# A change to a kernel

A Trainium2 kernel in raw Bass. Each change is traced through the code before it is run; then its result is given, and at the end why.

## The inputs

From the reference program:

~~~python
kernel_name = 'mk_macaron_d1_jaxref_r8_b7d470'
_drawn_inputs = setup_inputs
def setup_inputs(seed: int=0):
    np.random.seed(seed)
    _w = jnp.asarray
    def _L0_attn_setup():
        import jax, jax.numpy as jnp
        import numpy as np
        B, T, C = (4, 512, 128)
        H = 16
        D = C // H
        W_SCALE = 0.02
        key = jax.random.key(seed)
        ks = jax.random.split(key, 9)
        inp = {'x': jax.random.normal(ks[0], (B, T, C), dtype=jnp.float32)}
        for i, nm in enumerate(['q', 'k', 'v', 'o']):
            inp[f'W{nm}'] = jax.random.normal(ks[1 + i], (C, C), dtype=jnp.float32) * W_SCALE
            inp[f'b{nm}'] = jnp.zeros((C,), dtype=jnp.float32)
        return inp
    _L0_attn_in = _L0_attn_setup()
    def _L0_ffn_setup():
        import jax, jax.numpy as jnp
        import numpy as np
        E = 8
        K = 2
        CAP_FACTOR = 1.0
        key = jax.random.key(seed)
        k0, k1, k2, k3 = jax.random.split(key, 4)
        B, S, M, H = (4, 256, 128, 512)
        x = jax.random.normal(k0, (B, S, M), jnp.float32)
        wg = jax.random.normal(k1, (M, E), jnp.float32) * 0.02
        w1 = jax.random.normal(k2, (E, M, H), jnp.float32) * 0.02
        b1 = jnp.zeros((E, H), jnp.float32)
        w2 = jax.random.normal(k3, (E, H, M), jnp.float32) * 0.02
        b2 = jnp.zeros((E, M), jnp.float32)
        return {'x': x, 'wg': wg, 'w1': w1, 'b1': b1, 'w2': w2, 'b2': b2}
    _L0_ffn_in = _L0_ffn_setup()
    _d = {'L0_attn_x': _L0_attn_in['x'], 'L0_attn_Wq': _L0_attn_in['Wq'], 'L0_attn_bq': _L0_attn_in['bq'], 'L0_attn_Wk': _L0_attn_in['Wk'], 'L0_attn_bk': _L0_attn_in['bk'], 'L0_attn_Wv': _L0_attn_in['Wv'], 'L0_attn_bv': _L0_attn_in['bv'], 'L0_attn_Wo': _L0_attn_in['Wo'], 'L0_attn_bo': _L0_attn_in['bo'], 'L0_ffn_wg': _L0_ffn_in['wg'], 'L0_ffn_w1': _L0_ffn_in['w1'], 'L0_ffn_b1': _L0_ffn_in['b1'], 'L0_ffn_w2': _L0_ffn_in['w2'], 'L0_ffn_b2': _L0_ffn_in['b2']}
    _x0 = _d['L0_attn_x']
    _d['L0_attn_x'] = jax.random.normal(jax.random.fold_in(jax.random.key(seed), 1), (8, 512, 128), dtype=_x0.dtype)
    del _x0
    return _d
def setup_inputs(seed=0):
    import zlib
    import numpy as np
    out = dict(_drawn_inputs(seed))
    spreads = {'L0_attn_bq': (0.0, 2.0),
     'L0_attn_bk': (0.0, 2.0),
     'L0_attn_bv': (0.0, 0.369),
     'L0_attn_bo': (0.0, 0.1),
     'L0_ffn_b1': (0.0, 0.381),
     'L0_ffn_b2': (0.0, 0.1)}
    factors = {'L0_attn_Wq': 37.826, 'L0_attn_Wk': 23.844, 'L0_attn_Wv': 8.0}
    for name, (base, spread) in spreads.items():
        noise = np.random.default_rng([zlib.crc32(name.encode()), seed]).standard_normal(out[name].shape)
        drawn = base * np.exp(spread * noise) if base else spread * noise
        out[name] = jnp.asarray(drawn.astype(out[name].dtype))
    for name, factor in factors.items():
        out[name] = (out[name] * factor).astype(out[name].dtype)
    return out
~~~

## The kernel

This version passes the check below. Parts that the changes do not touch are left out, as marked.

~~~python
import concourse.bass as bass
from concourse import mybir
from contextlib import ExitStack
F32 = mybir.dt.float32
F32R = mybir.dt.float32r
BF16 = mybir.dt.bfloat16
F16 = mybir.dt.float16
I32 = mybir.dt.int32
ALU = mybir.AluOpType
ACT = mybir.ActivationFunctionType
AX = mybir.AxisListType.X
P = 128
NB, SEQ, C = 8, 512, 128
N = NB * SEQ
NT = N // P
GT = SEQ // P
NG = NT // GT
E, K, H = 8, 2, 512
HC = H // P
LD = 11
TOKEN0 = N // 2
EARLY = (NG // 2, NG // 2)
XB = 4
XW = C + K
XG = 8
YG = 4
AHEAD = 5
CAP = K * N // E
NCH = CAP // P
NSB = E * CAP // 512
HEADS, HD = 16, 8
EPS = 1e-5
FAR = -3e38
RSQRT_SEED = 1597463007.0
NEG_EIGHTH_SEED = RSQRT_SEED - 3 * 2.0 ** 23 - 2.0 ** 31
class Chain:
    def __init__(self, eng, sem):
        self.eng, self.sem, self.n = eng, sem, 0
    def add(self, ins):
        ins.then_inc(self.sem, 1)
        self.n += 1
    def wait(self, n=None):
        self.eng.wait_ge(self.sem, self.n if n is None else n)
    def then(self, ins):
        self.add(ins)
        self.wait()
def finish(steps):
    for _ in steps:
        pass
def macaron(nc, x_in, Wq, bq, Wk, bk, Wv, bv, Wo, bo, wg, w1, b1, w2, b2, out):
    ctx = ExitStack()
    with ctx:
        def sb(name, shape, dt=F32):
            return ctx.enter_context(nc.sbuf_tensor(name, shape, dt))
        def scoped(stage, name, shape, dt=F32):
            return stage.enter_context(nc.sbuf_tensor(name, shape, dt))
        def sem(name):
            return ctx.enter_context(nc.semaphore(name))
        def sems(name, n):
            return [sem(f"{name}{i}") for i in range(n)]
        xf = x_in.rearrange("b s c -> (b s) c")
        of = out.rearrange("b s c -> (b s) c")
        xn_dram = nc.dram_tensor("xn_dram", (N, C), F32, kind="Internal").ap()
        y_dram = nc.dram_tensor("y_dram", (E * CAP, C), F32, kind="Internal").ap()
        xw_dram = nc.dram_tensor("xw_dram", (N, XW), F32, kind="Internal").ap()
        acc_dram = nc.dram_tensor("acc_dram", (N + P, C), F32, kind="Internal").ap()
        def rows(dram, at, tiles=GT):
            return dram[bass.ds(at, tiles * P), :].rearrange("(t p) c -> p t c", p=P)
        ident = sb("ident", [P, P])
        tri = sb("tri", [P, P], BF16)
        ones_bf = sb("ones_bf", [P, P], BF16)
        iota_lo = sb("iota_lo", [P, P])
        iota16 = sb("iota16", [P, P], F16)
        prefer = sb("prefer", [P, E])
        iota_hi = sb("iota_hi", [P, NCH])
        expert_base = sb("expert_base", [P, E])
        token_id = sb("token_id", [P, NT])
        carry = sb("carry", [P, E, K * NT])
        head_mask = sb("head_mask", [P, HEADS])
        block_mask = sb("block_mask", [P, P])
        ones_row = sb("ones_row", [2, P])
        ones2 = sb("ones2", [2, P], F32R)
        part01 = sb("part01", [2, 2])
        wg_sb = sb("wg_sb", [P, E])
        WT = sb("WT", [P, 4, C])
        bcol = sb("bcol", [P, E * (HC + 1) + 1])
        nbq = sb("nbq", [P, 1])
        bq1 = sb("bq1", [P, 1])
        brow = sb("brow", [2, 3, C])
        bhi = sb("bhi", [2, 3, C], F32R)
        blo = sb("blo", [2, 3, C], F32R)
        bsum = sb("bsum", [2, 3, C])
        bpair = sb("bpair", [2, 3, C], F32R)
        wres = sb("wres", [P, E, 4, H], F32R)
        x_sb = sb("x_sb", [P, NT, C])
        stats = sb("stats", [P, NT, 6])
        mean = sb("mean", [P, NT])
# ... lines 98 to 101 left out
        slot = sb("slot", [P, K, NT], I32)
        gidx = sb("gidx", [P, E * NCH], I32)
        at = sb("at", [P, K * NT])
        base = sb("base", [P, K * NT])
        valid = sb("valid", [P, K * NT])
        slotf = sb("slotf", [P, K * NT])
        gap = sb("gap", [P, NT])
        e2 = sb("exp_gap_sb", [P, NT])
        total = sb("total", [P, NT])
        taken = sb("taken", [P, E, K])
        first_choice = sb("first_choice", [P, E * NCH])
        filled = sb("filled", [P, E * NCH])
        no_token = sb("no_token", [P, 1])
        targetf = sb("targetf", [P, E * NCH])
        target = sb("target", [P, E * NCH], I32)
        psum = ctx.enter_context(nc.psum_tensor("psum", [P, 8, 512], F32))
        bank = [psum[:, i] for i in range(8)]
        keys_values = psum[:, 2:4].rearrange("p b (t w c) -> p (b t) w c", t=2, w=2)
        answers = psum[:, 4:6].rearrange("p b (t c) -> p (b t) c", t=2)
        consts = sem("consts")
        const_chain = sem("const_chain")
        small_in = sems("small_in", 3)
        x_arrived = sems("x_arrived", 4)
        exp_raw_in = sems("exp_raw_in", E)
        exp_hi = sem("exp_hi")
        exp_lo = sem("exp_lo")
# ... lines 128 to 136 left out
        logits_done = sem("logits_done")
        xn_stored = sems("xn_stored", XB)
        gap_done = sem("gap_done")
        exp_gap = sem("exp_gap")
# ... lines 141 to 145 left out
        inverse_done = sem("inverse_done")
        gathered = sems("gathered", 4)
        xT_ready = sem("xT_ready")
        xh_ready = sem("xh_ready")
        xl_ready = sem("xl_ready")
        h_ready = sems("h_ready", HC)
        hf_ready = sems("hf_ready", HC)
        hh_ready = sems("hh_ready", HC)
        hl_ready = sems("hl_ready", HC)
        yT_ready = sem("yT_ready")
        ytr_ready = sem("ytr_ready")
        y_ready = sem("y_ready")
        y_stored = sems("y_stored", 2)
        yg_in = [sems(f"yg{k}_in", 4) for k in range(K)]
        yg_used = sems("yg_used", 2)
        xw_ready = sem("xw_ready")
        xw_stored = sem("xw_stored")
        acc_begun = sem("acc_begun")
        slot_rows_in = sems("slot_rows_in", XG)
        slot_gates = sem("slot_gates")
        targets_known = sem("targets_known")
        scattered = sems("scattered", YG)
        out_stored = sems("out_stored", 2)
        def row_scalars(ch, dve, t0, t1, others=iter(())):
            ts = slice(t0, t1)
            st, v, half, y, a = stats[:, ts], *(nw[:, q, ts] for q in range(4))
            def then(ins):
                ch.add(ins)
                done = ch.n
                next(others, None)
                ch.wait(done)
            ch.wait()
            ch.add(dve.tensor_tensor(a, st[:, :, 1], st[:, :, 4], ALU.subtract))
            ch.add(dve.tensor_tensor(y, st[:, :, 2], st[:, :, 5], ALU.add))
            then(dve.tensor_tensor(half, st[:, :, 1], st[:, :, 4], ALU.add))
            ch.add(dve.tensor_tensor(a, a, a, ALU.mult))
            then(dve.tensor_scalar(mean[:, ts], half, 0.5, None, ALU.mult))
            then(dve.scalar_tensor_tensor(a, a, C / 4, y, ALU.mult, ALU.add))
            then(dve.tensor_scalar(a, a, 1.0 / C, None, ALU.mult))
            ch.add(dve.tensor_scalar(v, a, EPS, None, ALU.add))
            then(dve.tensor_scalar(half, a, -0.5, -0.5 * EPS, ALU.mult, ALU.add))
            then(dve.tensor_scalar(y.bitcast(I32), v.bitcast(I32), -0.5, RSQRT_SEED, ALU.mult, ALU.add))
            for turn in range(3):
                then(dve.tensor_tensor(a, y, y, ALU.mult))
                then(dve.tensor_tensor(a, a, half, ALU.mult))
                then(dve.scalar_tensor_tensor(rstd[:, ts] if turn == 2 else y, a, 1.5, y, ALU.add, ALU.mult))
            dve.scalar_tensor_tensor(nmr[:, ts], mean[:, ts], -1.0, rstd[:, ts], ALU.mult, ALU.mult).then_inc(rstd_done, 1)
        def row_statistics(ch, dve, groups):
            for g in groups:
                dve.wait_ge(x_arrived[g % 4], 16 * (g // 4 + 1))
                for t in range(GT * g, GT * g + GT):
                    ch.add(dve.bn_stats(stats[:, t], x_sb[:, t]))
                    yield
        NBIAS = E * HC + E + 1
        def turn_bank(g):
            return bank[0] if g % 2 == 0 else bank[1]
        def transpose_weights(pe):
            pe.wait_ge(small_in[0], 64)
            for j in range(4):
                nc.tensor.transpose(bank[7][:, j * P:(j + 1) * P], wraw[:, j], ident[:])
            pe.wait_ge(small_in[1], 16 * 6)
            nc.tensor.transpose(bank[1][:, 0:NBIAS], brows[:], ident[0:NBIAS, 0:NBIAS]).then_inc(WT_ps, 1)
        PARTS = (0, NG // 2, NG)
        def logit_bank(g):
            return bank[2] if g < PARTS[1] else bank[6]
        def bias_pairs(dve, ch):
            dve.wait_ge(small_in[1], 16 * 6)
            ch.then(dve.tensor_copy(bhi[:], brow[:]))
            ch.add(dve.tensor_tensor(blo[:], brow[:], bhi[:].bitcast(F32), ALU.subtract))
            ch.then(dve.tensor_scalar(bsum[:], bhi[:].bitcast(F32), part01[:, 0:1], None, ALU.mult))
            ch.then(dve.scalar_tensor_tensor(bpair[:], blo[:].bitcast(F32), part01[:, 1:2], bsum[:], ALU.mult, ALU.add))
        class Route:
            def __init__(self, f, stage):
                self.f = f
                new = lambda name, shape, dt=F32: scoped(stage, f"{name}_{f}", shape, dt)
# ... lines 221 to 231 left out
                self.hif = new("hif", [P, K * NT])
                self.hi_oh = new("hi_oh", [P, K * NT, NCH])
                self.hi_tok = new("hi_tok", [P, K * NT, E * NCH], F16)
                self.lo = new("lo", [P, K * NT, P], F16)
                self.away = new("away", [P, 2, 16 - LD, P])
                self.xb = XB if f == 0 else NG
                self.xns = new("xns", [P, self.xb, GT, C if f == 0 else XW])
                self.xnT = new("xnT", [P, 2, SEQ])
            def sync(self, sp):
                for g in range(NG):
                    sp.wait_ge(norm_dve, g + 1)
                    sp.wait_ge(norm_act, g + 1)
                    sp.dma_start(rows(xn_dram, g * SEQ), self.xns[:, g % XB]).then_inc(xn_stored[g % XB], 16)
                for u in range(XB):
                    sp.wait_ge(xn_stored[u], 16 * NG // XB)
            def sync_wide(self, sp):
                for g in range(NG):
                    sp.dma_start(rows(acc_dram, g * SEQ), x_sb[:, GT * g:GT * g + GT]).then_inc(acc_begun, 16)
                sp.dma_start(acc_dram[N:N + P, :], x_sb[:, 0]).then_inc(acc_begun, 16)
                sp.wait_ge(norm_dve, 2 * NG)
                sp.wait_ge(norm_act, 2 * NG)
                sp.wait_ge(xw_ready, 2)
                for g in range(NG):
                    sp.dma_start(rows(xw_dram, g * SEQ), self.xns[:, g]).then_inc(xw_stored, 16)
                sp.wait_ge(xw_stored, 16 * NG)
                sp.wait_ge(acc_begun, 16 * (NG + 1))
            def buffer_free(self, eng, g):
                if self.f == 0 and g >= XB:
                    eng.wait_ge(xn_stored[g % XB], 16 * (g // XB))
                    eng.wait_ge(turned, g - XB + 1)
            def scalar_norm(self, act):
                f = self.f
                def norm(g):
                    act.wait_ge(rstd_done, 2 * f + (1 if g < EARLY[f] else 2))
                    self.buffer_free(act, g)
                    t = GT * g + GT - 1
                    nc.scalar.activation(self.xns[:, g % self.xb, GT - 1, 0:C], x_sb[:, t], ACT.Identity,
                                         bias=nmr[:, t:t + 1], scale=rstd[:, t:t + 1]).then_inc(norm_act, 1)
                def xnT_out(g):
                    act.wait_ge(turned, NG * f + g + 1)
                    if g >= 2:
                        act.wait_ge(logits_done, NG * f + g - 1)
                    nc.scalar.copy(self.xnT[:, g % 2], turn_bank(g)[:]).then_inc(xnT_ready, 1)
# ... lines 275 to 280 left out
            def scalar_gate(self, act):
                act.wait_ge(gap_done, self.f + 1)
                nc.scalar.activation(e2[:], gap[:], ACT.Exp).then_inc(exp_gap, 1)
            def tensor(self, pe):
# ... lines 285 to 293 left out
                def logits(g):
                    pe.wait_ge(xnT_ready, NG * f + g + 1)
                    for t in range(GT):
                        at_e = (GT * g + t) * E
                        last = nc.tensor.matmul(logit_bank(g)[:, at_e:at_e + E], self.xnT[:, g % 2, t * P:(t + 1) * P], wg_sb[:], start=True, stop=True)
                    last.then_inc(logits_done, 1)
# ... lines 300 to 310 left out
                for q in range(4):
                    Q = 4 * f + q
# ... lines 313 to 321 left out
            def expert_columns(self, dve, q):
                js = slice(16 * q, 16 * q + 16)
                dve.tensor_tensor(self.hi_tok[:, js].rearrange("p j (e h) -> p j e h", e=E),
                                  self.chosen_token[:, js].unsqueeze(3).to_broadcast([P, 16, E, NCH]),
                                  self.hi_oh[:, js].unsqueeze(2).to_broadcast([P, 16, E, NCH]), ALU.mult).then_inc(hi_ready, 1)
            def low_rows(self, dve, q):
                for j in range(16 * q, 16 * q + LD):
                    last = dve.tensor_scalar(self.lo[:, j], iota16[:], self.lof[:, j:j + 1], None, ALU.is_equal)
                last.then_inc(lo_ready, 1)
# ... lines 331 to 339 left out
            def top2(self, dve, ch, part):
# ... lines 341 to 346 left out
                for k in range(K):
# ... lines 348 to 354 left out
                    if k == 0:
                        ch.then(dve.scalar_tensor_tensor(L, oh[0], FAR, logits, ALU.mult, ALU.add))
            def vector(self, dve, ch):
                f = self.f
                def normed(groups):
                    for g in groups:
                        self.buffer_free(dve, g)
                        for t in range(GT * g, GT * g + GT - 1):
                            last = dve.tensor_scalar(self.xns[:, g % self.xb, t % GT, 0:C], x_sb[:, t], mean[:, t:t + 1], rstd[:, t:t + 1], ALU.subtract, ALU.mult)
                            if t == GT * g + GT - 2:
                                last.then_inc(norm_dve, 1)
                            yield
                early = normed(range(EARLY[f]))
                row_scalars(ch, dve, GT * EARLY[f], NT, early)
                finish(early)
                finish(normed(range(EARLY[f], NG)))
                if f == 0:
                    dve.wait_ge(consts, 1)
                for part in range(len(PARTS) - 1):
                    dve.wait_ge(logits_done, NG * f + PARTS[part + 1])
                    self.top2(dve, ch, part)
                choice, pos, cum = self.choice, self.pos, self.cum
                dve.tensor_tensor(gap[:], self.m2[:], self.m[:], ALU.subtract).then_inc(gap_done, 1)
                ch.add(dve.memset(cum[:, 0, 0:1], 0.0))
                ch.add(dve.tensor_tensor(pos[:], choice[:], expert_base[:].unsqueeze(1).to_broadcast([P, K * NT, E]), ALU.mult))
                for k in range(K):
                    ks = slice(k * NT, (k + 1) * NT)
                    ch.add(dve.tensor_tensor(self.chosen_token[:, ks], choice[:, ks], token_id[:].unsqueeze(2).to_broadcast([P, NT, E]), ALU.mult))
                ch.wait()
                if f == 0:
                    ch.add(dve.tensor_reduce(base[:], pos[:], AX, ALU.add))
                else:
                    self.row_gates(dve, ch)
                dve.wait_ge(counts_done, f + 1)
                fl = lambda a: a.rearrange("p e j -> p (e j)")
                ch.then(dve.tensor_tensor_scan(fl(cum[:])[:, 1:], bank[4][:, 0:E * K * NT - 1], fl(carry[:])[:, 1:], 0.0, ALU.add, ALU.mult))
                ch.then(dve.scalar_tensor_tensor(fl(cum[:]), bank[3], -1.0, fl(cum[:]), ALU.add, ALU.add))
                ch.then(dve.tensor_tensor(pos[:], cum[:].rearrange("p e j -> p j e"), choice[:], ALU.mult))
                ch.then(dve.tensor_reduce(at[:], pos[:], AX, ALU.add))
                ch.then(dve.tensor_copy(self.at_i[:], at[:]))
                ch.then(dve.tensor_scalar(self.at_i[:], self.at_i[:], P - 1, None, ALU.bitwise_and))
                dve.tensor_copy(self.lof[:], self.at_i[:]).then_inc(slots_known, 1)
                dve.wait_ge(slots_known, f + 1)
                ch.add(dve.tensor_tensor(self.hif[:], at[:], self.lof[:], ALU.subtract))
                hif_known = ch.n
                self.low_rows(dve, 0)
                ch.wait(hif_known)
                ch.then(dve.tensor_tensor(self.hi_oh[:], self.hif[:].unsqueeze(2).to_broadcast([P, K * NT, NCH]),
                                          iota_hi[:].unsqueeze(1).to_broadcast([P, K * NT, NCH]), ALU.is_equal))
                self.expert_columns(dve, 0)
                for q in range(1, 4):
                    self.low_rows(dve, q)
                    self.expert_columns(dve, q)
                if f == 1:
                    ch.then(dve.tensor_reduce(taken[:], bank[4].rearrange("p (e k t) -> p e k t", e=E, k=K), AX, ALU.add))
                dve.wait_ge(inverse_done, f + 1)
                ch.then(dve.tensor_scalar(gidx[:], bank[5][:, 0:E * NCH], float(TOKEN0), None, ALU.add))
            def row_gates(self, dve, ch):
                column = lambda k: self.xns[:, :, :, C + k]
                by_row = lambda a: a.rearrange("p (g t) -> p g t", t=GT)
                dve.wait_ge(exp_gap, self.f + 1)
                ch.then(dve.tensor_scalar(total[:], e2[:], 1.0, None, ALU.add))
                ch.then(dve.reciprocal(gap[:], total[:]))
                dve.tensor_scalar(column(0), by_row(gap[:]), 0.5, None, ALU.mult).then_inc(xw_ready, 1)
                dve.scalar_tensor_tensor(column(1), by_row(gap[:]), 0.5, by_row(e2[:]), ALU.mult, ALU.mult).then_inc(xw_ready, 1)
            @staticmethod
            def slot_targets(dve, ch):
                ch.then(dve.tensor_tensor(taken[:, :, 1], taken[:, :, 0], taken[:, :, 1], ALU.add))
                ch.then(dve.tensor_scalar(taken[:], taken[:], -float(TOKEN0), None, ALU.add))
                at_slot = token_id[:, 0:NCH].unsqueeze(1).to_broadcast([P, E, NCH])
                by_slot = lambda a: a[:].rearrange("p (e h) -> p e h", e=E)
                ch.add(dve.tensor_tensor(by_slot(first_choice), at_slot, taken[:, :, 0:1].to_broadcast([P, E, NCH]), ALU.is_lt))
                ch.add(dve.tensor_tensor(by_slot(filled), at_slot, taken[:, :, 1:2].to_broadcast([P, E, NCH]), ALU.is_lt))
                ch.then(dve.tensor_scalar(no_token[:], token_id[:, 0:1], -1.0, -float(TOKEN0 + N), ALU.mult, ALU.add))
                ch.then(dve.tensor_scalar(targetf[:], gidx[:], no_token[:], None, ALU.add))
                ch.then(dve.tensor_tensor(targetf[:], targetf[:], filled[:], ALU.mult))
                dve.tensor_scalar(target[:], targetf[:], no_token[:], None, ALU.subtract).then_inc(targets_known, 1)
            @staticmethod
            def slots_and_gates(dve, ch, f):
                bias_pairs(dve, ch)
                ch.then(dve.tensor_scalar(valid[:], at[:], float(CAP), None, ALU.is_lt))
                ch.then(dve.tensor_tensor(slotf[:], at[:], valid[:], ALU.mult))
                ch.then(dve.tensor_tensor(slot[:].rearrange("p k t -> p (k t)"), slotf[:], base[:], ALU.add))
                dve.wait_ge(exp_gap, f + 1)
                vk = lambda k: valid[:, k * NT:(k + 1) * NT]
                ch.then(dve.tensor_scalar(total[:], e2[:], 1.0, None, ALU.add))
                ch.then(dve.reciprocal(gap[:], total[:]))
                ch.add(dve.scalar_tensor_tensor(gate[:, 0], gap[:], 0.5, vk(0), ALU.mult, ALU.mult))
                ch.then(dve.tensor_tensor(e2[:], e2[:], gap[:], ALU.mult))
                ch.then(dve.scalar_tensor_tensor(gate[:, 1], e2[:], 0.5, vk(1), ALU.mult, ALU.mult))
        class Experts:
            def __init__(self, f, stage):
                self.f, self.b = f, NSB * f
                new = lambda name, shape, dt=F32: scoped(stage, f"{name}_{f}", shape, dt)
                self.xg = new("xg", [P, 4, GT, C] if f == 0 else [P, XG, GT, XW])
                self.xh = new("xh", [P, 2, 512], F32R)
                self.xl = new("xl", [P, 2, 512], F32R)
                self.hf = new("hf", [P, HC, 512])
                self.hh = new("hh", [P, 2, HC, 512], F32R)
                self.hl = new("hl", [P, 2, HC, 512], F32R)
                self.yT = new("yT", [P, 512])
                self.y_sb = new("y_sb", [P, 2 if f == 0 else YG, GT, C])
                if f == 1:
                    self.gs = new("gs", [P, YG, GT])
                    self.dg = new("dg", [P, 2, GT])
            STEPS = NSB + 2
            def sync(self, sp):
                for s in range(2, self.STEPS):
                    sp.wait_ge(y_ready, self.b + s - 1)
                    sp.dma_start(rows(y_dram, (s - 2) * 512), self.y_sb[:, s % 2]).then_inc(y_stored[s % 2], 16)
                for u in range(2):
                    sp.wait_ge(y_stored[u], 16 * NSB // 2 * (self.f + 1))
            def gather_and_scatter(self, gp):
                def gather(s):
                    if s >= XG:
                        gp.wait_ge(xT_ready, NSB + s - XG + 1)
                        gp.wait_ge(slot_gates, s - XG + 1)
                    for t in range(GT):
                        j = GT * s + t
                        gp.indirect_dma_start(out=self.xg[:, s % XG, t], out_offset=None, in_=xw_dram,
                                              in_offset=bass.IndirectOffsetOnAxis(ap=gidx[:, j:j + 1], axis=0)).then_inc(slot_rows_in[s % XG], 16)
                def scatter(s):
                    if s == 0:
                        gp.wait_ge(targets_known, 1)
                    elif s % 2 == 0:
                        for before in (s - 2, s - 1):
                            gp.wait_ge(scattered[before % YG], 64 * (before // YG + 1))
                    gp.wait_ge(y_ready, NSB + s + 1)
                    for t in range(GT):
                        j = GT * s + t
                        gp.indirect_dma_start(out=acc_dram, out_offset=bass.IndirectOffsetOnAxis(ap=target[:, j:j + 1], axis=0),
                                              in_=self.y_sb[:, s % YG, t], in_offset=None, compute_op=ALU.add).then_inc(scattered[s % YG], 16)
                for s in range(AHEAD):
                    gather(s)
                for s in range(NSB):
                    scatter(s)
                    if s + AHEAD < NSB:
                        gather(s + AHEAD)
            def gpsimd(self, gp):
                for s in range(NSB):
                    S = self.b + s
                    if s >= 2:
                        gp.wait_ge(xT_ready, S - 1)
                    for t in range(GT):
                        j = GT * s + t
                        gp.indirect_dma_start(out=self.xg[:, s % 4, t], out_offset=None, in_=xn_dram,
                                              in_offset=bass.IndirectOffsetOnAxis(ap=gidx[:, j:j + 1], axis=0)).then_inc(gathered[s % 4], 16)
            def tensor(self, pe):
                b = self.b
# ... lines 504 to 555 left out
            def scalar(self, act):
                b = self.b
                def high(s):
                    act.wait_ge(xT_ready, b + s + 1)
                    nc.scalar.copy(self.xh[:, s % 2], bank[0][:]).then_inc(xh_ready, 1)
# ... lines 561 to 577 left out
                for s in range(self.STEPS):
                    if s >= 2:
                        y_out(s - 2)
                    for c in range(HC):
                        if s < NSB:
                            hidden(s, c)
                        if c == 0 and s + 1 < NSB:
                            high(s + 1)
            def vector(self, dve, ch):
                b = self.b
                def weights_low(e):
                    dve.tensor_tensor(wres[:, e, 2:4], wexp_raw[:, e], wres[:, e, 0:2].bitcast(F32), ALU.subtract).then_inc(exp_lo, 1)
                def low(s):
                    dve.wait_ge(xh_ready, b + s + 1)
                    dve.tensor_tensor(self.xl[:, s % 2], bank[0][:], self.xh[:, s % 2].bitcast(F32), ALU.subtract).then_inc(xl_ready, 1)
                def h_high(s, c):
                    dve.wait_ge(hf_ready[c], b + s + 1)
                    dve.tensor_copy(self.hh[:, s % 2, c], self.hf[:, c]).then_inc(hh_ready[c], 1)
                def h_low(s, c):
                    if c < HC - 1:
                        dve.wait_ge(hh_ready[c], b + s + 1)
                    else:
                        dve.wait_ge(hf_ready[c], b + s + 1)
                    dve.tensor_tensor(self.hl[:, s % 2, c], self.hf[:, c], self.hh[:, s % 2, c].bitcast(F32), ALU.subtract).then_inc(hl_ready[c], 1)
                def gates_of(s):
                    one, other = (self.xg[:, s % XG, :, C + k] for k in range(K))
                    ch.then(dve.tensor_tensor(self.dg[:, 0], one, other, ALU.subtract))
                    ch.then(dve.tensor_tensor(self.dg[:, 1], self.dg[:, 0], first_choice[:, GT * s:GT * s + GT], ALU.mult))
                    dve.tensor_tensor(self.gs[:, s % YG], self.dg[:, 1], other, ALU.add).then_inc(slot_gates, 1)
                def gated_rows(s):
                    dve.wait_ge(ytr_ready, b + s + 1)
                    dve.wait_ge(slot_gates, s + 1)
                    if s >= YG:
                        dve.wait_ge(scattered[s % YG], 64 * (s // YG))
                    for t in range(GT):
                        last = dve.tensor_scalar(self.y_sb[:, s % YG, t], bank[6][:, t * P:(t + 1) * P], self.gs[:, s % YG, t:t + 1], None, ALU.mult)
                    last.then_inc(y_ready, 1)
                def y_rows(s):
                    u = s % 2
                    dve.wait_ge(ytr_ready, b + s + 1)
                    if b + s >= 2:
                        dve.wait_ge(y_stored[u], 16 * ((b + s) // 2))
                    dve.tensor_copy(self.y_sb[:, u].rearrange("p t c -> p (t c)"), bank[6][:]).then_inc(y_ready, 1)
                if b == 0:
                    for e in range(E // 2):
# ... lines 623 to 677 left out
        YB = 4
        class Gather:
            def __init__(self, stage, f):
                self.f = f
                self.yg = scoped(stage, f"yg_{f}", [P, YB, K, GT, C])
            def gpsimd(self, gp):
                f = self.f
                for n in range(NG):
                    G = NG * f + n
                    for k in range(K):
                        if f == 0 and n >= 1:
                            gp.wait_ge(yg_used[k], G)
                        for t in range(GT):
                            gp.indirect_dma_start(out=self.yg[:, n % YB, k, t], out_offset=None, in_=y_dram,
                                                  in_offset=bass.IndirectOffsetOnAxis(ap=slot[:, k, GT * n + t:GT * n + t + 1], axis=0)).then_inc(yg_in[k][n % YB], 16)
        class Attention:
            STEPS = NG + 2
            def __init__(self, stage, gather):
                new = lambda name, shape: scoped(stage, name, shape)
                self.yg = gather.yg
# ... lines 698 to 720 left out
                def q(n):
                    pe.wait_ge(anT_ready, n + 1)
                    if n >= 1:
                        pe.wait_ge(qT_ready, n)
                    nc.tensor.matmul(bank[1][:], WT[:, 0], self.anT[:, n % 2], start=True, stop=True).then_inc(q_ready, 1)
# ... lines 726 to 746 left out
                def query(n):
                    pe.wait_ge(kv_masked, 2 * n + 2)
                    pe.wait_ge(qT_ready, n + 1)
                    for t in range(GT):
                        last = nc.tensor.matmul(answers[:, t, 0:C + HEADS], self.qT[:, n % 2, t * P:(t + 1) * P], self.kv[:, n % 2], start=True, stop=True)
                    last.then_inc(num_ready, 1)
# ... lines 753 to 782 left out
            def scalar(self, act):
# ... lines 784 to 791 left out
                def anT_out(n):
                    act.wait_ge(an_turned, n + 1)
                    if n >= 2:
                        act.wait_ge(kv_ready, n - 1)
                    nc.scalar.copy(self.anT[:, n % 2], bank[0][:]).then_inc(anT_ready, 1)
# ... lines 797 to 814 left out
                def attT_out(n):
                    act.wait_ge(att_turned, n + 1)
                    if n >= 2:
                        act.wait_ge(o_ready, n - 1)
                    nc.scalar.copy(self.attT[:, n % 2], bank[6][:]).then_inc(attT_ready, 1)
                for s in range(self.STEPS):
# ... lines 821 to 825 left out
                    if s < NG:
                        norm(s)
                        anT_out(s)
            def vector(self, dve, ch):
                def add_rows(n, k):
                    dve.wait_ge(yg_in[k][n % YB], 64 * (n // YB + 1))
# ... lines 832 to 883 left out
                def q_sum(n):
                    dve.wait_ge(q_parts, n + 1)
                    if n >= 2:
                        dve.wait_ge(num_ready, n - 1)
                    dve.scalar_tensor_tensor(self.qT[:, n % 2], bank[1][:], bq1[:], self.qe[:, n % 2], ALU.add, ALU.max).then_inc(qT_ready, 1)
                def kv_mask(n):
# ... lines 890 to 893 left out
                    dve.tensor_tensor(self.kv[:, u, 0:C], bank[4][:, 0:C], block_mask[:], ALU.mult).then_inc(kv_masked, 1)
                    dve.tensor_tensor(self.kv[:, u, C:C + HEADS], head_mask[:], bank[4][:, C:C + 1].to_broadcast([P, HEADS]), ALU.mult).then_inc(kv_masked, 1)
                def den_max(n):
                    dve.wait_ge(num_ready, n + 1)
                    dve.tensor_scalar(self.den[:, n % 2], answers[:, :, C:C + HEADS], 1e-6, None, ALU.max).then_inc(den_step, 1)
                def den_inverse(n):
                    dve.wait_ge(den_step, 2 * n + 1)
                    dve.reciprocal(self.den[:, n % 2], self.den[:, n % 2]).then_inc(den_step, 1)
                def divide(n):
# ... lines 903 to 906 left out
                    dve.tensor_tensor(self.att[:, u].rearrange("p t (h d) -> p t h d", d=HD), answers[:, :, 0:C].rearrange("p t (h d) -> p t h d", d=HD),
                                      self.den[:, u].unsqueeze(3).to_broadcast([P, GT, HEADS, HD]), ALU.mult).then_inc(att_ready, 1)
                def residual(n):
                    dve.wait_ge(o_ready, n + 1)
                    xb = x_sb[:, GT * n:GT * n + GT]
                    dve.tensor_tensor(xb, bank[7].rearrange("p (t c) -> p t c", c=C), xb, ALU.add).then_inc(x_summed, 1)
                def statistics(n):
                    dve.wait_ge(x_summed, n + 1)
                    for t in range(GT * n, GT * n + GT):
                        ch.add(dve.bn_stats(stats[:, t], x_sb[:, t]))
# ... lines 917 to 947 left out
        def dve_chain(dve):
            if chain[0] is None:
                chain[0] = Chain(dve, dve_step)
            chain[0].eng = dve
            return chain[0]
        act_steps = [None]
        def act_chain(act):
            if act_steps[0] is None:
                act_steps[0] = Chain(act, act_step)
            act_steps[0].eng = act
            return act_steps[0]
        raw_stage = ExitStack()
        wexp_raw = scoped(raw_stage, "wexp_raw", [P, E, 2, H])
        with ExitStack() as stage, nc.Block() as block:
            route = Route(0, stage)
            wraw = scoped(stage, "wraw", [P, 4, C])
            brows = scoped(stage, "brows", [NBIAS, P])
            def load_expert(eng, e):
                eng.dma_start(wexp_raw[:, e, 0], w1[e]).then_inc(exp_raw_in[e], 16)
                eng.dma_start(wexp_raw[:, e, 1].rearrange("p (c m) -> p c m", m=C), w2[e].rearrange("(c p) m -> p c m", p=P)).then_inc(exp_raw_in[e], 16)
            @block.sync
            def _(sp):
                for g in range(NG):
                    if g >= 4:
                        sp.wait_ge(x_arrived[g % 4], 16)
                    sp.dma_start(x_sb[:, g * GT:(g + 1) * GT, :], rows(xf, g * SEQ)).then_inc(x_arrived[g % 4], 16)
                for e in range(E):
                    load_expert(sp, e)
                route.sync(sp)
            @block.gpsimd
            def _(gp):
                ch = Chain(gp, const_chain)
                ch.add(nc.gpsimd.memset(ident[:], 0.0))
                ch.add(nc.gpsimd.memset(tri[:], 1.0))
                ch.add(nc.gpsimd.memset(head_mask[:], 1.0))
                ch.add(nc.gpsimd.memset(ones_row[:], 1.0))
                ch.add(nc.gpsimd.memset(part01[:], 0.0))
                ch.add(nc.gpsimd.memset(ones_bf[:], 1.0))
                ch.then(nc.gpsimd.memset(carry[:], 1.0))
                fl = dict(allow_small_or_imprecise_dtypes=True)
                ch.add(nc.gpsimd.affine_select(out=ident[:], in_=ident[:], compare_op=ALU.not_equal, fill=1.0, base=0, pattern=[[-1, P]], channel_multiplier=1))
                ch.add(nc.gpsimd.affine_select(out=tri[:], in_=tri[:], compare_op=ALU.is_ge, fill=0.0, base=0, pattern=[[1, P]], channel_multiplier=-1))
                ch.add(nc.gpsimd.affine_select(out=part01[:], in_=part01[:], compare_op=ALU.not_equal, fill=1.0, base=0, pattern=[[-1, 2]], channel_multiplier=1))
                ch.add(nc.gpsimd.memset(carry[:, :, 0:1], 0.0))
                ch.then(nc.gpsimd.affine_select(out=head_mask[:], in_=head_mask[:], compare_op=ALU.is_ge, fill=0.0, base=0, pattern=[[-HD, HEADS]], channel_multiplier=1))
                ch.then(nc.gpsimd.affine_select(out=head_mask[:], in_=head_mask[:], compare_op=ALU.is_ge, fill=0.0, base=HD - 1, pattern=[[HD, HEADS]], channel_multiplier=-1))
                ch.add(nc.gpsimd.tensor_copy(block_mask[:].rearrange("p (h d) -> p h d", d=HD), head_mask[:].unsqueeze(2).to_broadcast([P, HEADS, HD])))
                ch.add(nc.gpsimd.iota(iota_lo[:], pattern=[[1, P]], base=0, channel_multiplier=0, **fl))
                ch.add(nc.gpsimd.iota(prefer[:], pattern=[[-1, E]], base=E, channel_multiplier=0, **fl))
                ch.add(nc.gpsimd.iota(iota_hi[:], pattern=[[P, NCH]], base=0, channel_multiplier=0, **fl))
                ch.add(nc.gpsimd.iota(expert_base[:], pattern=[[CAP, E]], base=0, channel_multiplier=0, **fl))
                ch.then(nc.gpsimd.iota(token_id[:], pattern=[[P, NT]], base=-TOKEN0, channel_multiplier=1, **fl))
                ch.add(nc.gpsimd.tensor_copy(iota16[:], iota_lo[:]))
                nc.gpsimd.tensor_copy(ones2[:], ones_row[:]).then_inc(consts, 1)
                for j, W in enumerate((Wq, Wk, Wv, Wo)):
                    gp.dma_start(wraw[:, j], W).then_inc(small_in[0], 16)
                gp.dma_start(brows[0:E * HC], b1.rearrange("e (c p) -> (e c) p", p=P)).then_inc(small_in[1], 16)
                gp.dma_start(brows[E * HC:E * HC + E], b2).then_inc(small_in[1], 16)
                gp.dma_start(brows[NBIAS - 1:NBIAS], bq.rearrange("(a n) -> a n", a=1)).then_inc(small_in[1], 16)
                for j, bias in enumerate((bk, bv, bo)):
                    gp.dma_start(brow[:, j], bias.rearrange("(a n) -> a n", a=1).to_broadcast([2, C])).then_inc(small_in[1], 16)
            @block.scalar
            def _(act):
                act.dma_start(wg_sb[:], wg).then_inc(small_in[2], 16)
                route.scalar_norm(act)
                act.wait_ge(WT_ps, 1)
                nc.scalar.copy(WT[:].rearrange("p w c -> p (w c)"), bank[7][:]).then_inc(WT_sb, 1)
                by_expert = bcol[:, 0:E * (HC + 1)].rearrange("p (e c) -> p e c", c=HC + 1)
                nc.scalar.copy(by_expert[:, :, 0:HC], bank[1][:, 0:E * HC].rearrange("p (e c) -> p e c", c=HC))
                nc.scalar.copy(by_expert[:, :, HC], bank[1][:, E * HC:E * HC + E])
                nc.scalar.activation(bq1[:], bank[1][:, NBIAS - 1:NBIAS], ACT.Identity, bias=1.0)
                nc.scalar.mul(nbq[:], bank[1][:, NBIAS - 1:NBIAS], -1.0).then_inc(WT_sb, 1)
                for e in range(E):
                    act.wait_ge(exp_raw_in[e], 32)
                    nc.scalar.copy(wres[:, e, 0:2], wexp_raw[:, e]).then_inc(exp_hi, 1)
                route.scalar_rows(act, act_chain(act))
                route.scalar_gate(act)
            @block.tensor
            def _(pe):
                pe.wait_ge(consts, 1)
                pe.wait_ge(small_in[2], 16)
                route.tensor(pe)
            @block.vector
            def _(dve):
                ch = dve_chain(dve)
                finish(row_statistics(ch, dve, range(EARLY[0])))
                late = row_statistics(ch, dve, range(EARLY[0], NG))
                row_scalars(ch, dve, 0, GT * EARLY[0], late)
                finish(late)
                route.vector(dve, ch)
        def experts_block(f):
            with ExitStack() as stage, nc.Block() as block:
                experts = Experts(f, stage)
                @block.sync
                def _(sp):
                    if f == 0:
                        experts.sync(sp)
                @block.gpsimd
                def _(gp):
                    if f == 0:
                        experts.gpsimd(gp)
                    else:
                        experts.gather_and_scatter(gp)
                @block.tensor
                def _(pe):
                    experts.tensor(pe)
                @block.scalar
                def _(act):
                    experts.scalar(act)
                @block.vector
                def _(dve):
                    experts.vector(dve, dve_chain(dve))
        experts_block(0)
        raw_stage.close()
        with ExitStack() as stage, nc.Block() as block:
            gather = Gather(stage, 0)
            attention = Attention(stage, gather)
            @block.gpsimd
            def _(gp):
                nc.gpsimd.memset(attention.vv[:, :, :, C:C + 1], 1.0).then_inc(ones_col, 1)
                gather.gpsimd(gp)
            @block.tensor
            def _(pe):
                attention.tensor(pe)
            @block.scalar
            def _(act):
                attention.scalar(act)
            @block.vector
            def _(dve):
                attention.vector(dve, dve_chain(dve))
        with ExitStack() as stage, nc.Block() as block:
            route = Route(1, stage)
            @block.sync
            def _(sp):
                route.sync_wide(sp)
            @block.scalar
            def _(act):
                route.scalar_norm(act)
                route.scalar_gate(act)
                route.scalar_rows(act, act_chain(act))
            @block.tensor
            def _(pe):
                route.tensor(pe)
            @block.vector
            def _(dve):
                route.vector(dve, dve_chain(dve))
        experts_block(1)
        with nc.Block() as block:
            halves = N // 2
            def half(dram, h):
                return dram[h * halves:(h + 1) * halves, :].rearrange("(p t) c -> p (t c)", p=P)
            def copy_out(eng, h):
                for u in range(YG):
                    eng.wait_ge(scattered[u], 64 * NSB // YG)
                eng.dma_start(half(of, h), half(acc_dram, h)).then_inc(out_stored[h], 16)
                eng.wait_ge(out_stored[h], 16)
            @block.sync
            def _(sp):
                copy_out(sp, 0)
            @block.scalar
            def _(act):
                copy_out(act, 1)
_INS = ["L0_attn_x", "L0_attn_Wq", "L0_attn_bq", "L0_attn_Wk", "L0_attn_bk", "L0_attn_Wv", "L0_attn_bv", "L0_attn_Wo",
        "L0_attn_bo", "L0_ffn_wg", "L0_ffn_w1", "L0_ffn_b1", "L0_ffn_w2", "L0_ffn_b2"]
_OUTS = [((8, 512, 128), "float32")]
def kernel(**inputs):
    import numpy as _np
    import concourse.bacc as _bacc
    from concourse import mybir as _mybir
    from concourse.bass_utils import run_bass_kernel_spmd as _run
    nc = _bacc.Bacc("TRN2", target_bir_lowering=False, num_devices=1)
    arrays, args = {}, []
    for name in _INS:
        a = _np.ascontiguousarray(inputs[name])
        arrays[f"in_{name}"] = a
        args.append(nc.dram_tensor(f"in_{name}", a.shape, _mybir.dt.from_np(a.dtype), kind="ExternalInput").ap())
    for i, (shape, dtype) in enumerate(_OUTS):
        args.append(nc.dram_tensor(f"out_{i}", shape, _mybir.dt.from_np(_np.dtype(dtype)), kind="ExternalOutput").ap())
    macaron(nc, *args)
    r = _run(nc, [arrays], core_ids=[0])
    return r.results[0]["out_0"]
~~~

## The check

Each version is built for the chip and then run in the instruction-level simulator with its race detector on. The run must end, and the outputs must be finite and agree with the reference within bounds. A version can fail by a data race, a semaphore race, a deadlock, NaN or inf, wrong values, a read of memory that it has not written, or a refusal by the build. The simulator fills memory that was never written with NaN and refuses most reads of bytes that still belong to an earlier tile.

## Change 1, to the kernel above

~~~diff
--- before.py
+++ after.py
@@ -63,7 +63,7 @@
         xn_dram = nc.dram_tensor("xn_dram", (N, C), F32, kind="Internal").ap()
         y_dram = nc.dram_tensor("y_dram", (E * CAP, C), F32, kind="Internal").ap()
         xw_dram = nc.dram_tensor("xw_dram", (N, XW), F32, kind="Internal").ap()
-        acc_dram = nc.dram_tensor("acc_dram", (N + P, C), F32, kind="Internal").ap()
+        yt_dram = nc.dram_tensor("yt_dram", (K * N + P, C), F32, kind="Internal").ap()
         def rows(dram, at, tiles=GT):
             return dram[bass.ds(at, tiles * P), :].rearrange("(t p) c -> p t c", p=P)
         ident = sb("ident", [P, P])
@@ -78,6 +78,7 @@
         carry = sb("carry", [P, E, K * NT])
         head_mask = sb("head_mask", [P, HEADS])
         block_mask = sb("block_mask", [P, P])
+        zeros = sb("zeros", [P, GT, C])
         ones_row = sb("ones_row", [2, P])
         ones2 = sb("ones2", [2, P], F32R)
         part01 = sb("part01", [2, 2])
@@ -160,7 +161,9 @@
         yg_used = sems("yg_used", 2)
         xw_ready = sem("xw_ready")
         xw_stored = sem("xw_stored")
-        acc_begun = sem("acc_begun")
+        yt_cleared = sem("yt_cleared")
+        yt_in = [sems(f"yt{k}_in", NG) for k in range(K)]
+        yt_added = sem("yt_added")
         slot_rows_in = sems("slot_rows_in", XG)
         slot_gates = sem("slot_gates")
         targets_known = sem("targets_known")
@@ -245,16 +248,12 @@
                 for u in range(XB):
                     sp.wait_ge(xn_stored[u], 16 * NG // XB)
             def sync_wide(self, sp):
-                for g in range(NG):
-                    sp.dma_start(rows(acc_dram, g * SEQ), x_sb[:, GT * g:GT * g + GT]).then_inc(acc_begun, 16)
-                sp.dma_start(acc_dram[N:N + P, :], x_sb[:, 0]).then_inc(acc_begun, 16)
                 sp.wait_ge(norm_dve, 2 * NG)
                 sp.wait_ge(norm_act, 2 * NG)
                 sp.wait_ge(xw_ready, 2)
                 for g in range(NG):
                     sp.dma_start(rows(xw_dram, g * SEQ), self.xns[:, g]).then_inc(xw_stored, 16)
                 sp.wait_ge(xw_stored, 16 * NG)
-                sp.wait_ge(acc_begun, 16 * (NG + 1))
             def buffer_free(self, eng, g):
                 if self.f == 0 and g >= XB:
                     eng.wait_ge(xn_stored[g % XB], 16 * (g // XB))
@@ -426,9 +425,10 @@
                 ch.add(dve.tensor_tensor(by_slot(first_choice), at_slot, taken[:, :, 0:1].to_broadcast([P, E, NCH]), ALU.is_lt))
                 ch.add(dve.tensor_tensor(by_slot(filled), at_slot, taken[:, :, 1:2].to_broadcast([P, E, NCH]), ALU.is_lt))
                 ch.then(dve.tensor_scalar(no_token[:], token_id[:, 0:1], -1.0, -float(TOKEN0 + N), ALU.mult, ALU.add))
-                ch.then(dve.tensor_scalar(targetf[:], gidx[:], no_token[:], None, ALU.add))
+                ch.then(dve.scalar_tensor_tensor(targetf[:], first_choice[:], -float(N), gidx[:], ALU.mult, ALU.add))
+                ch.then(dve.tensor_scalar(targetf[:], targetf[:], no_token[:], None, ALU.add))
                 ch.then(dve.tensor_tensor(targetf[:], targetf[:], filled[:], ALU.mult))
-                dve.tensor_scalar(target[:], targetf[:], no_token[:], None, ALU.subtract).then_inc(targets_known, 1)
+                dve.tensor_scalar(target[:], targetf[:], no_token[:], float(N), ALU.subtract, ALU.add).then_inc(targets_known, 1)
             @staticmethod
             def slots_and_gates(dve, ch, f):
                 bias_pairs(dve, ch)
@@ -462,8 +462,10 @@
                 for s in range(2, self.STEPS):
                     sp.wait_ge(y_ready, self.b + s - 1)
                     sp.dma_start(rows(y_dram, (s - 2) * 512), self.y_sb[:, s % 2]).then_inc(y_stored[s % 2], 16)
+                    sp.dma_start(rows(yt_dram, (s - 2) * 512), zeros[:]).then_inc(yt_cleared, 16)
                 for u in range(2):
                     sp.wait_ge(y_stored[u], 16 * NSB // 2 * (self.f + 1))
+                sp.wait_ge(yt_cleared, 16 * NSB)
             def gather_and_scatter(self, gp):
                 def gather(s):
                     if s >= XG:
@@ -476,14 +478,11 @@
                 def scatter(s):
                     if s == 0:
                         gp.wait_ge(targets_known, 1)
-                    elif s % 2 == 0:
-                        for before in (s - 2, s - 1):
-                            gp.wait_ge(scattered[before % YG], 64 * (before // YG + 1))
                     gp.wait_ge(y_ready, NSB + s + 1)
                     for t in range(GT):
                         j = GT * s + t
-                        gp.indirect_dma_start(out=acc_dram, out_offset=bass.IndirectOffsetOnAxis(ap=target[:, j:j + 1], axis=0),
-                                              in_=self.y_sb[:, s % YG, t], in_offset=None, compute_op=ALU.add).then_inc(scattered[s % YG], 16)
+                        gp.indirect_dma_start(out=yt_dram, out_offset=bass.IndirectOffsetOnAxis(ap=target[:, j:j + 1], axis=0),
+                                              in_=self.y_sb[:, s % YG, t], in_offset=None).then_inc(scattered[s % YG], 16)
                 for s in range(AHEAD):
                     gather(s)
                 for s in range(NSB):
@@ -983,6 +982,7 @@
                 ch.add(nc.gpsimd.memset(ones_row[:], 1.0))
                 ch.add(nc.gpsimd.memset(part01[:], 0.0))
                 ch.add(nc.gpsimd.memset(ones_bf[:], 1.0))
+                ch.add(nc.gpsimd.memset(zeros[:], 0.0))
                 ch.then(nc.gpsimd.memset(carry[:], 1.0))
                 fl = dict(allow_small_or_imprecise_dtypes=True)
                 ch.add(nc.gpsimd.affine_select(out=ident[:], in_=ident[:], compare_op=ALU.not_equal, fill=1.0, base=0, pattern=[[-1, P]], channel_multiplier=1))
@@ -1092,21 +1092,35 @@
             def _(dve):
                 route.vector(dve, dve_chain(dve))
         experts_block(1)
-        with nc.Block() as block:
-            halves = N // 2
-            def half(dram, h):
-                return dram[h * halves:(h + 1) * halves, :].rearrange("(p t) c -> p (t c)", p=P)
-            def copy_out(eng, h):
-                for u in range(YG):
-                    eng.wait_ge(scattered[u], 64 * NSB // YG)
-                eng.dma_start(half(of, h), half(acc_dram, h)).then_inc(out_stored[h], 16)
-                eng.wait_ge(out_stored[h], 16)
+        with ExitStack() as stage, nc.Block() as block:
+            yt = scoped(stage, "yt", [P, K, NT, C])
+            def load(eng, g):
+                for k in range(K):
+                    eng.dma_start(yt[:, k, GT * g:GT * g + GT], rows(yt_dram, k * N + g * SEQ)).then_inc(yt_in[k][g], 16)
+            def store(eng, g):
+                eng.wait_ge(yt_added, 2 * g + 2)
+                eng.dma_start(rows(of, g * SEQ), x_sb[:, GT * g:GT * g + GT]).then_inc(out_stored[g % 2], 16)
             @block.sync
             def _(sp):
-                copy_out(sp, 0)
+                for u in range(YG):
+                    sp.wait_ge(scattered[u], 64 * NSB // YG)
+                for g in range(NG):
+                    load(sp, g)
+                for u in range(2):
+                    sp.wait_ge(out_stored[u], 16 * NG // 2)
             @block.scalar
             def _(act):
-                copy_out(act, 1)
+                for g in range(NG):
+                    store(act, g)
+            @block.vector
+            def _(dve):
+                for g in range(NG):
+                    xb = x_sb[:, GT * g:GT * g + GT]
+                    for k in range(K):
+                        dve.wait_ge(yt_in[k][g], 16)
+                        if k == 1:
+                            dve.wait_ge(yt_added, 2 * g + 1)
+                        dve.tensor_tensor(xb, xb, yt[:, k, GT * g:GT * g + GT], ALU.add).then_inc(yt_added, 1)
 _INS = ["L0_attn_x", "L0_attn_Wq", "L0_attn_bq", "L0_attn_Wk", "L0_attn_bk", "L0_attn_Wv", "L0_attn_bv", "L0_attn_Wo",
         "L0_attn_bo", "L0_ffn_wg", "L0_ffn_w1", "L0_ffn_b1", "L0_ffn_w2", "L0_ffn_b2"]
 _OUTS = [((8, 512, 128), "float32")]
~~~

### Trace

1. The hunks, in order.
- `acc_dram` (N+P rows) becomes `yt_dram` (K*N+P = 8320 rows of 512 bytes).
- New SBUF tensor `zeros` [P, 4, 128], 2 KiB per partition.
- `acc_begun` goes; `yt_cleared`, `yt_in` (2 x 8) and `yt_added` come, 17 more semaphores net.
- `sync_wide` loses the copy of `x_sb` to DRAM and its wait.
- `slot_targets` gains an operation on `targetf`, and the last one adds N.
- `Experts.sync` (block 0 only) stores `zeros` to `yt_dram` and waits.
- `scatter` loses the even-s waits and `compute_op`.
- GpSimd gains a memset of `zeros`.
- The last block loads `yt`, adds it into `x_sb` on VectorE and stores from ScalarE's queue.

2. Sizes. N = 4096, CAP = 2*4096/8 = 1024, NCH = 8, NSB = 8192/512 = 16, NG = 8, NT = 32. Token rows of `yt_dram` are 0..8191 and spare rows are 8192..8319.

3. Is every token row cleared? `for s in range(2, self.STEPS)` with STEPS = 18 gives s-2 = 0..15, so `rows(yt_dram, (s - 2) * 512)` covers 0..511, a middle trip 7 covers 3584..4095, and the last covers 7680..8191. All 8192 rows are covered. `sp.wait_ge(yt_cleared, 16 * NSB)` waits for 256 = 16 transfers of 16, the full total, so partial counts of overlapping transfers cannot satisfy it. The block ends after that and the scatters are two blocks later. Clear before scatter is ordered.

4. Who writes `zeros` first? `ch.add(nc.gpsimd.memset(zeros[:], 0.0))` precedes `ch.then(nc.gpsimd.memset(carry[:], 1.0))`, whose wait counts every earlier chain instruction. The stores come in the next block. The memset has no input, and no neighbour in that run touches its bytes. The shapes [p, t, c] match `rows`.

5. Targets. `no_token` = -(p - 2048) - (2048 + 4096) = -(p + 4096). New `targetf` = gidx - 4096*first_choice, then minus (p + 4096), times `filled`, minus `no_token`, plus 4096.
- Filled first choice: gidx, in 0..4095.
- Filled second choice: gidx + 4096, in 4096..8191.
- Unfilled: 0 + p + 4096 + 4096 = 8192 + p, at most 8319.
All are in bounds and exact in fp32, being well below 2^24.

6. Are `first_choice` and `filled` complete before their new position of use? Both are `ch.add`, and the `ch.then` for `no_token` waits for the whole chain count; the new `ch.then` comes after it. The int32 `gidx` as a second tensor is converted on load, and the immediates are fp32; the final operation mixes one pointer scalar and one immediate, of which only the pointer has a dtype to match. These operands are legal for VectorE.

7. Does `first_choice` really tell k? The position scan runs over e, then j = k*NT + t, and `base`/`taken` use the same k-major split, so an expert's slots hold all first choices, then second ones. `taken[:, :, 0]` is the k = 0 count per expert. If it exceeds 1024, all of that expert's slots are first choices, still right. A dropped choice has no slot and its cleared row adds zero. Each (k, token) pair thus owns one row, so plain writes replace the accumulation with the same values.

8. Removed waits: `scattered[before % YG]` at even s. They kept two experts' adds to the same token apart. With separate rows for k = 0 and 1, token rows no longer meet. What of `y_sb` slot reuse? `gated_rows` waits `scattered[s % YG]` at 64*(s // YG): s = 4 needs 64, s = 7 needs 64 on sem 3, s = 15 needs 192. Since scatter s follows `y_ready` NSB+s+1, the next increments of a semaphore follow that wait, so each threshold has one set of increments.

9. Spare rows: do two transfers write the same one? Yes where slots are unfilled: expert 0's last chunk is in s = 1, expert 1's in s = 3, and both can name row 8192 + p for the same p. VectorE's ring only orders scatter s after scatter s-4, so that ring does not order s = 1 and s = 3. The Trainium skill's page on DMA says that two transfers on one queue are not ordered in their writes without the completion semaphore. On strict terms the last chunks of two experts with no semaphore between are an unordered write-write pair, now wider than before.

10. How much does step 9 weigh? Nothing reads rows 8192..8319: `load` reads k*N + g*SEQ + 0..511, last 4096 + 3584 + 511 = 8191. The values cannot change. In the earlier version the waits came only at even s, so the four chunks of s and of s+1 (one expert's eight) were unordered among themselves; an expert with fewer than 896 filled slots would have two chunks adding into the same spare row. A shared offset in the rows after attention makes loads spread by perhaps a couple of hundred around 1024, so such overlaps likely occurred, without a complaint. That argues that the detector does not report these, but accumulating writes might be treated differently, and the printed lines do not settle that. It stays a risk.

11. Last block loads. SP waits all four `scattered[u]` at 64*16//4 = 256, the full total of four steps of four transfers, then loads. This orders `yt` after the scatters in DRAM, and also after their reads of `y_sb`, whose SBUF bytes `yt` may reuse. `yt` takes 2*32*128*4 = 32 KiB, far below the roughly 74 KiB of expert tensors released before it.

12. Adds. g = 0: k = 0 waits `yt_in[0][0]` 16, increments `yt_added` to 1; k = 1 waits 16 and 1, increments to 2. g = 4: the waits are 9 and the value ends at 10. g = 7: 15, then 16. The same-engine read after write on `xb` is guarded by the wait. Each `yt_in` semaphore carries one transfer, so 16 means landed. `store` waits 2g + 2 before reading `x_sb`; g = 7 waits 16.

13. Is `x_sb` still the residual? It was the source of the removed `acc_dram` fill, and printed lines of the second route and experts only read it. Some expert lines are left out, including parts of `vector`; nothing printed writes it. Removing the copy leaves no outstanding reader.

14. End: SP waits `out_stored[u]` at 16*8//2 = 64, four stores each, the complete totals. The outputs cover rows g*512..g*512+511 for g = 0..7, all 4096.

15. Space in the tightest printed phase, experts 0: about 100 KiB lasting tensors, 32 KiB `wexp_raw`, 62 KiB expert tensors, plus 2 KiB, near 196 of 208 KiB. The printed semaphores plus 17 appear below the 256 on the core, of which some are reserved, though some declarations are left out.

16. Weighing: values, bounds, lifetimes and counts close. The riskiest new access is the plain scatter into `yt_dram`; its token rows are closed by the `first_choice` term of `targetf`, while the spare rows overlap without harm to values. A race report on those spare rows is the only failure that remains possible. The forecast is a pass, with that reservation.

Verdict before the run: it passes the check (chance of passing: 70 in 100).

### Result

The version failed with a data race.

~~~text
RaceCondition: Single-core race (core 0)
WRITE(yt_dram) without proper synchronization with prior op WRITE(yt_dram) that updates scattered1 to 256, but this WRITE only waited on scattered1 >= 192. Both are SDMA packets (numbered per (queue, engine) ring, over the whole run, in the order their producers registered them): prior is packet #257 on SWDGE queue 0 (qPoolDynamic) engine 8; current is packet #265 on SWDGE queue 0 (qPoolDynamic) engine 8: same ring (engine 8), but no packet from #257 up to (not including) #265 carries DMB or WB, and a bit on the later packet itself orders nothing before it. Remedy: DMB or WB on the earlier pac [cut]
Prior Instruction I-4566 :  PL DMACopy out=[dt.float32@yt_dram_set:[[128, 8320], [1, 128]]] in=[dt.float32@y_sb_1_set+896:[[2048, 128], [1, 128]], dt.int32@target_set+55:[[64, 128], [1, 1]], R[Pool_last_index_4564]] queue=qPoolDynamic mode=Copy oob_is_err=True cce_op=AluOpType.bypass single_packet=False ant_dge_precooked=False  update:S[scattered1]+=16
Current Instruction I-4592 :  PL DMACopy out=[dt.float32@yt_dram_set:[[128, 8320], [1, 128]]] in=[dt.float32@y_sb_1_set+1920:[[2048, 128], [1, 128]], dt.int32@target_set+63:[[64, 128], [1, 1]], R[Pool_last_index_4590]] queue=qPoolDynamic mode=Copy oob_is_err=True cce_op=AluOpType.bypass single_packet=False ant_dge_precooked=False  update:S[scattered3]+=16
~~~

## Trying a fix

Step 9: `target` columns 55 and 63 are the last chunks of experts 6 and 7 (s = 13 and 15), both naming rows 8192 + p; s = 15 has waited only for `scattered1` >= 192, not 256. Each slot needs its own spare row; message cut at its remedy.

~~~diff
--- before.py
+++ after.py
@@ -64,5 +64,5 @@
         y_dram = nc.dram_tensor("y_dram", (E * CAP, C), F32, kind="Internal").ap()
         xw_dram = nc.dram_tensor("xw_dram", (N, XW), F32, kind="Internal").ap()
-        yt_dram = nc.dram_tensor("yt_dram", (K * N + P, C), F32, kind="Internal").ap()
+        yt_dram = nc.dram_tensor("yt_dram", (K * N + E * CAP, C), F32, kind="Internal").ap()
         def rows(dram, at, tiles=GT):
             return dram[bass.ds(at, tiles * P), :].rearrange("(t p) c -> p t c", p=P)
@@ -113,5 +113,5 @@
         first_choice = sb("first_choice", [P, E * NCH])
         filled = sb("filled", [P, E * NCH])
-        no_token = sb("no_token", [P, 1])
+        no_token = sb("no_token", [P, E * NCH])
         targetf = sb("targetf", [P, E * NCH])
         target = sb("target", [P, E * NCH], I32)
@@ -425,9 +425,9 @@
                 ch.add(dve.tensor_tensor(by_slot(first_choice), at_slot, taken[:, :, 0:1].to_broadcast([P, E, NCH]), ALU.is_lt))
                 ch.add(dve.tensor_tensor(by_slot(filled), at_slot, taken[:, :, 1:2].to_broadcast([P, E, NCH]), ALU.is_lt))
-                ch.then(dve.tensor_scalar(no_token[:], token_id[:, 0:1], -1.0, -float(TOKEN0 + N), ALU.mult, ALU.add))
+                ch.then(dve.scalar_tensor_tensor(by_slot(no_token), at_slot, float(TOKEN0 + N), expert_base[:].unsqueeze(2).to_broadcast([P, E, NCH]), ALU.add, ALU.add))
                 ch.then(dve.scalar_tensor_tensor(targetf[:], first_choice[:], -float(N), gidx[:], ALU.mult, ALU.add))
-                ch.then(dve.tensor_scalar(targetf[:], targetf[:], no_token[:], None, ALU.add))
+                ch.then(dve.tensor_tensor(targetf[:], targetf[:], no_token[:], ALU.subtract))
                 ch.then(dve.tensor_tensor(targetf[:], targetf[:], filled[:], ALU.mult))
-                dve.tensor_scalar(target[:], targetf[:], no_token[:], float(N), ALU.subtract, ALU.add).then_inc(targets_known, 1)
+                dve.scalar_tensor_tensor(target[:], targetf[:], float(N), no_token[:], ALU.add, ALU.add).then_inc(targets_known, 1)
             @staticmethod
             def slots_and_gates(dve, ch, f):
~~~

An unfilled slot now targets 8192 + 1024e + 128h + p, at most 16383, its own row inside the larger `yt_dram`; filled slots keep their rows, so no two scatters meet. `no_token` grows by 252 bytes per partition, which fits the estimate of step 15. The remaining risks are a use of `no_token` in left-out lines and a later fault that this race hid; both look small. Chance of passing: 85 in 100.

The patched version passed the check.

The run confirms that the patched version passes with its race detector on; it was not run on a chip. The patch cures the fault: every unfilled slot has its own spare row, also within one expert, and no wait returns. It gives up 8064 more DRAM rows and 252 bytes per partition for `no_token`. The five edits were run only together, so none is proven alone. A spare row for each slot is more than the rule asks: slots whose scatters are ordered by a wait may share one.

## Why change 1 failed

The deciding rule is that one ring does not order two writes without the completion semaphore; it comes from the message and the Trainium skill's DMA page. Before the change, the even-s loop over `before` awaited both scatters of the previous expert, which kept the spare-row writes of different experts apart.

On a chip the output would not be harmed: the final `load` stops at row 8191, so only the checker objects.

The trace in hindsight. Step 10 went wrong. Step 9 had the pair type exactly, spare row 8192 + p written by the last chunks of adjacent experts with no semaphore between, and step 10 then argued that "the detector does not report these".

That rested on a guess that experts with fewer than 896 filled slots had occurred in the passing run. Nothing printed showed such counts. The inherited complaint-free run therefore proved nothing about unordered spare writes, and those were accumulating writes in any case. That the values stay right does not close a data race, which the check lists separately.

Total slots equal total choices, 8192, so any imbalance leaves unfilled slots.

Step 8 considered only token rows when closing the removed waits. Its reading of the `y_sb` slot waits, and the value and clearing checks in steps 3 to 7, stand. Step 3 only miscounts the blocks: the attention block and the second route block lie between, so the scatters come three blocks later, and the order holds.

To carry over. When a change removes the semaphore waits between indirect scatters, list every destination row that two of them can share, padding rows included, and count an unordered pair as a race even if nothing reads those rows.
